# A change to a kernel

A Trainium2 kernel in raw Bass. Each change is traced through the code before it is run; then its result is given, and at the end why.

## The kernel

This version passes the check below. Parts that the changes do not touch are left out, as marked.

~~~python
from contextlib import ExitStack
import concourse.bass as bass
from concourse import mybir
ALU = mybir.AluOpType
ACT = mybir.ActivationFunctionType
F32 = mybir.dt.float32
F16 = mybir.dt.float16
BF16 = mybir.dt.bfloat16
I32 = mybir.dt.int32
U32 = mybir.dt.uint32
AX = mybir.AxisListType
PARAMS = ["time_decay", "time_first", "g1", "b1", "tmk", "tmv", "tmr", "g2", "b2", "cmk", "cmr"]
MIXES = ["tmk", "tmv", "tmr", "cmk"]
def rwkv_plus_expert_choice(nc, x, chan_cols, chan_rows, W_tm, W_cm, W_cp, Wr, br, W_up, b_up_t, W_down, b_down, out):
    B, T, C = x.shape
    E = Wr.shape[1]
    NGRP, _, F = W_up.shape
    EG = E // NGRP
    P = 128
    assert C == P and T == 4 * P and E == B and EG == 2
    Q = T // P
    NTOK = B * T
    NF = B * Q
    KTOP = NTOK // E
    NG = KTOP // P
    FJ = [min(P, F - P * j) for j in range((F + P - 1) // P)]
    NJ = W_cm.shape[1] // C
    TP = T + 2
    ROW = C + E
    PAIRS = B // 2
    LN_EPS, WKV_EPS, NEG_INF = 1e-5, 1e-8, -1e38
    LO, HI = 32, KTOP // 32
    TINY, SCALE = 2.0 ** -126, 2.0 ** 100
    EXP_STEPS = (64, 32, 16, 8, 4, 2, 1)
    MAN_BITS = 23
    TURN_STEPS = 7
    assert len(EXP_STEPS) == 7 and 1 + TURN_STEPS * (PAIRS - 1) + 1 == MAN_BITS
    CH = P // E
    W = NTOK // CH
    xn_rows = nc.dram_tensor("xn_rows", [NTOK, ROW], F32, kind="Internal").ap()
    y_base = nc.dram_tensor("y_base", [NTOK, C], F32, kind="Internal").ap()
# ... lines 42 to 46 left out
    with ctx:
        def sb(name, shape, dt=F32):
            return ctx.enter_context(nc.sbuf_tensor(name, shape, dt))
        def pb(name, shape, dt=F32):
            return ctx.enter_context(nc.psum_tensor(name, shape, dt))
        def sem(name):
            return ctx.enter_context(nc.semaphore(name))
        xtok = sb("xtok", [P, B, T])
        htok = sb("htok", [P, B, T])
        xT = sb("xT", [P, B, TP])
        kd = sb("kd", [P, B, T])
        st = sb("st", [P, B, TP])
        vb = sb("vb", [P, B, T])
        rb = sb("rb", [P, B, T])
        ca = sb("ca", [P, B, T])
        cb = sb("cb", [P, B, T])
# ... lines 63 to 65 left out
        negw = sb("negw", [P, 1])
        col = {n: par[:, i:i + 1] for i, n in enumerate(PARAMS)}
# ... lines 68 to 107 left out
        slot_lo = sb("slot_lo", [P, 2 * P], I32)
        hi16 = sb("hi16", [P, 2 * P], F16)
        lo16 = sb("lo16", [P, 2 * P], F16)
        centred = sb("centred", [P, 2 * P], F16)
        assert NTOK // 2 <= 2048
        oh_lo = xtok[:, :, :].rearrange("p b t -> p (b t)").bitcast(F16).rearrange("p (l n) -> p l n", l=LO)
        oh_hi = htok[:, :, :].rearrange("p b t -> p (b t)").bitcast(F16)[:, 0:HI * 2 * P]\
            .rearrange("p (h n) -> p h n", h=HI)
        idxf = sb("idxf", [LO, E * HI])
        idx = sb("idx", [P, E * NG], U32)
        gath = sb("gath", [P, E, NG, ROW])
        xt_flat = xtok[:, :, :].rearrange("p b t -> p (b t)")
        ht_flat = htok[:, :, :].rearrange("p b t -> p (b t)")
        n_x = 2 * KTOP
        xg = xt_flat[:, 0:n_x].rearrange("p (s n) -> p s n", s=2)
        yo = xt_flat[:, n_x:2 * n_x].rearrange("p (s k c) -> p s k c", s=2, k=NG)
        mid = ht_flat[:, 0:2 * len(FJ) * KTOP].rearrange("p (s j n) -> p s j n", s=2, j=len(FJ))
        tp = [pb("tp0", [P, T]), pb("tp1", [P, T])]
        mm = [pb("mm0", [P, T]), pb("mm1", [P, T])]
        mv_ps = pb("mv_ps", [P, T])
        moe = [pb("moe0", [P, T]), pb("moe1", [P, T])]
        small = pb("small", [P, T])
        lg = small[:, 0:NF * E].rearrange("p (f e) -> p f e", e=E)
        cps = small[:, NF * E:NF * E + 1]
        sel_ps = small[:, NF * E + 8:NF * E + 16]
        pt_ps = small[:, 0:W]
        sl_ps = tp[1]
        idx_ps = tp[0][0:LO, 0:E * HI].rearrange("l (e h) -> l e h", e=E)
        kvr_ps = [(mm[0], mm[1], mv_ps), (moe[0], moe[1], tp[1])]
        kk_ps = [mm[0], mm[1], small]
        x_loaded = [sem(f"x_loaded{b}") for b in range(B)]
        w_loaded = sem("w_loaded")
        late_loaded = sem("late_loaded")
        base_copied = sem("base_copied")
        pool_step = sem("pool_step")
        consts_ready = sem("consts_ready")
        dve_step = sem("dve_step")
        act_step = sem("act_step")
        weights_ready = sem("weights_ready")
        mv_ready = sem("mv_ready")
# ... lines 148 to 166 left out
        m_ready = sem("m_ready")
        ab_ready = sem("ab_ready")
        relu_ready = sem("relu_ready")
        abexp_ready = sem("abexp_ready")
        s_ready = sem("s_ready")
        lns_ready = sem("lns_ready")
        e_ready = sem("e_ready")
        eexp_ready = sem("eexp_ready")
        aa_ready = sem("aa_ready")
# ... lines 176 to 192 left out
        onehot_ready = sem("onehot_ready")
        idx_psum = sem("idx_psum")
        idx_ready = sem("idx_ready")
# ... lines 196 to 228 left out
        N_LOADS, N_LATE = 16 * len(loads), 16 * len(late)
        parts = [(0, 1), (2, 3, 4), (5, 6, 7)]
        rs_part = {b: n + 1 for n, mine in enumerate(parts) for b in mine}
        ORDER = [("ln", 0), ("ln", 1), ("ln", 2), ("ln", 3), ("eexp", 0), ("eexp", 1), ("eexp", 2), ("fetch", 0),
# ... lines 233 to 243 left out
        SPLIT_FROM = 5
# ... lines 245 to 250 left out
        def position(b):
            return (0 if b < 2 else len(EXP_STEPS) + 1 + TURN_STEPS * (b // 2 - 1)) + 3 * (b % 2)
        def rsqrt(engine, link, k, part):
            y, t, u = rs[:, 0:k, part], nt[:, 0:k, part], va[:, 0:k, part]
            link(engine.tensor_scalar(y.bitcast(I32), u.bitcast(I32), -0.5, float(0x5F3759DF), ALU.mult, ALU.add))
            for _ in range(3):
                link(engine.tensor_tensor(t, y, y, ALU.mult))
                link(engine.tensor_tensor(t, t, u, ALU.mult))
                link(engine.tensor_scalar(t, t, -0.5, 1.5, ALU.mult, ALU.add))
                link(engine.tensor_tensor(y, y, t, ALU.mult))
        block = ctx.enter_context(nc.Block())
        @block.sync
        def _(sp):
            def tiles(t, b):
                return t[:, b, :].rearrange("p (q c) -> p q c", q=Q)
# ... lines 266 to 272 left out
            with sp.Fori(0, PAIRS) as i:
                sp.wait_ge(xn_ready, i * 2 + 2)
                sp.dma_start(rows_v[:, bass.ts(i, 2 * Q), 0:C],
                             htok[:, bass.ts(i, 2), :].rearrange("p b (q c) -> p (b q) c", q=Q)).then_inc(rows_stored, 16)
            sp.wait_ge(prob_ready, 1)
            sp.dma_start(rows_v[:, :, C:ROW], prob[:, :, :]).then_inc(probs_stored, 16)
# ... lines 279 to 288 left out
            sp.wait_ge(out_stored, 16 * B)
            sp.wait_ge(rows_stored, 16 * PAIRS)
            sp.wait_ge(probs_stored, 16)
        @block.gpsimd
        def _(pool):
            n = [0]
            def link(ins):
                n[0] += 1
                ins.then_inc(pool_step, 1)
                pool.wait_ge(pool_step, n[0])
            g = nc.gpsimd
            g.memset(st[:, :, 0:1], NEG_INF)
# ... lines 301 to 316 left out
            for k, mine in enumerate(parts):
                pool.wait_ge(mv_ready, k + 1)
                part = slice(mine[0] * Q, (mine[-1] + 1) * Q)
                g.tensor_scalar(va[:, 0, part], mv[:, part, 1], 1.0, LN_EPS, ALU.mult, ALU.add)
# ... lines 321 to 323 left out
                g.tensor_scalar(nb[:, part], nb[:, part], -1.0, 0.0, ALU.mult, ALU.add).then_inc(rs_ready, 1)
            pool.wait_ge(w_loaded, N_LOADS)
            g.tensor_scalar(om[:, :], par[:, :], -1.0, 1.0, ALU.mult, ALU.add)
            g.tensor_scalar(negw[:, :], col["time_decay"], -1.0, 0.0, ALU.mult, ALU.add)
            g.tensor_scalar(wrow[:, :], wrow[:, :], col["time_decay"], None, ALU.mult)
            g.tensor_tensor(wtm[:, :], wtm[:, :], mixrow[:, 0:3, :].rearrange("p n c -> p (n c)"), ALU.mult)
            link(g.tensor_tensor(wcm[:, :].rearrange("p (j c) -> p j c", j=NJ), wcm[:, :].rearrange("p (j c) -> p j c", j=NJ),
                                 mixrow[:, 3:4, :].broadcast_to([P, NJ, C]), ALU.mult))
            pool.sem_inc(weights_ready, 1)
            pool.wait_ge(xp_ready, 1)
            pool.wait_ge(rows_stored, 16 * PAIRS)
            for b in range(B):
                link(g.tensor_scalar(htok[:, b, :], xT[:, b, 0:T], omc["tmr"], None, ALU.mult))
                pool.wait_ge(r_copied, b + 1)
                g.tensor_tensor(rb[:, b, :], rb[:, b, :], htok[:, b, :], ALU.add).then_inc(r_ready, 1)
            pool.wait_ge(probs_stored, 16)
            pool.wait_ge(base_copied, 16)
            pool.wait_ge(idx_ready, 1)
            def gather(e):
                for k in range(NG):
                    g.indirect_dma_start(out=gath[:, e, k, :], out_offset=None, in_=xn_rows[:, :],
                                         in_offset=bass.IndirectOffsetOnAxis(ap=idx[:, e * NG + k:e * NG + k + 1], axis=0),
                                         ).then_inc(gathered[e], 16)
            def scatter(e):
                s = e % 2
                pool.wait_ge(yo_ready, e + 1)
                for k in range(NG):
                    g.indirect_dma_start(out=y_base[:, :],
                                         out_offset=bass.IndirectOffsetOnAxis(ap=idx[:, e * NG + k:e * NG + k + 1], axis=0),
                                         in_=yo[:, s, k, :], in_offset=None, compute_op=ALU.add).then_inc(scattered[s], 16)
            def landed(e):
                pool.wait_ge(scattered[e % 2], 16 * NG * (e // 2 + 1))
                pool.sem_inc(yo_added, 1)
            ahead = 4
            gather(0)
            link(g.memset(mid[:, :, len(FJ) - 1, :], 1.0))
            pool.sem_inc(mid_ones, 1)
            for e in range(1, ahead):
                gather(e)
            for e in range(E):
                if e:
                    landed(e - 1)
                scatter(e)
                if e + ahead < E:
                    gather(e + ahead)
            landed(E - 1)
        @block.scalar
        def _(act):
            a = nc.scalar
            for dst, src in loads:
                act.dma_start(dst, src).then_inc(w_loaded, 16)
            a.preload_act_table_set("natural_log_exp_and_others")
            for b in range(B + 1):
                if b < B:
                    act.wait_ge(xT_psum, b + 1)
                    a.copy(xT[:, b, 1:T + 1], tp[b % 2][:, :]).then_inc(xT_ready, 1)
                if b == 0:
                    act.wait_ge(w_loaded, N_LOADS)
                else:
                    act.wait_ge(lgT_psum, b)
                    a.activation(rb[0:E, b - 1, :], mm[(b - 1) % 2][0:E, :], ACT.Identity, bias=brc[:, 0:1]).then_inc(lgT_ready, 1)
            def h_token_major(b):
                act.wait_ge(rs_ready, rs_part[b])
                act.wait_ge(x_loaded[b], 16)
                for q in range(Q):
                    f = b * Q + q
                    last = a.activation(vb[:, b, P * q:P * q + P], xtok[:, b, P * q:P * q + P], ACT.Identity,
                                        bias=nb[:, f:f + 1], scale=rs[:, 1, f:f + 1])
                last.then_inc(h_ready, 1)
            h_token_major(0)
            act.wait_ge(lmax_ready, 1)
            a.activation(prob[:, :, :], prob[:, :, :], ACT.Exp).then_inc(lexp_ready, 1)
            def h_channel_major(b):
                act.wait_ge(hT_psum, b + 1)
                a.activation(ca[:, b, :], tp[b == 1][:, :], ACT.Identity, bias=col["b1"], scale=col["g1"]).then_inc(hT_ready, 1)
            def copy_r(b):
                act.wait_ge(r_psum, b + 1)
                a.copy(rb[:, b, :], kvr_ps[b % 2][2][:, :]).then_inc(r_copied, 1)
            def abexp(i):
                act.wait_ge(ab_ready, i + 1)
                act.wait_ge(r_psum, 2 * i + 2)
                a.activation(ca[:, 2 * i:2 * i + 2, :], kd[:, 2 * i:2 * i + 2, :], ACT.Relu, bias=negw[:, 0:1]).then_inc(relu_ready, 1)
                act.wait_ge(relu_ready, i + 1)
                a.activation(ca[:, 2 * i:2 * i + 2, :], ca[:, 2 * i:2 * i + 2, :], ACT.Exp, scale=-1.0)
                a.activation(cb[:, 2 * i:2 * i + 2, :], cb[:, 2 * i:2 * i + 2, :], ACT.Exp).then_inc(abexp_ready, 1)
            h_channel_major(0)
            h_token_major(1)
            h_channel_major(1)
            for i in range(PAIRS):
                for b in (2 * i, 2 * i + 1):
                    copy_r(b)
                    if b + 2 < B:
                        h_token_major(b + 2)
                        h_channel_major(b + 2)
                abexp(i)
            def ln(i):
                act.wait_ge(s_ready, 2 * i + 2)
                a.activation(st[:, 2 * i:2 * i + 2, 0:T], st[:, 2 * i:2 * i + 2, 0:T], ACT.Ln,
                             bias=weps[:, 0:1]).then_inc(lns_ready, 1)
            def eexp(i):
                act.wait_ge(e_ready, i + 1)
                a.activation(ca[:, 2 * i:2 * i + 2, :], ca[:, 2 * i:2 * i + 2, :], ACT.Exp, scale=-1.0)
                a.activation(cb[:, 2 * i:2 * i + 2, :], cb[:, 2 * i:2 * i + 2, :], ACT.Exp).then_inc(eexp_ready, 1)
            def gates(i):
                act.wait_ge(e_ready, i + 1)
                if i == 0:
                    act.wait_ge(r_ready, B)
                a.activation(kd[:, 2 * i:2 * i + 2, :], kd[:, 2 * i:2 * i + 2, :], ACT.Sigmoid, bias=col["time_first"])
                a.activation(rb[:, 2 * i:2 * i + 2, :], rb[:, 2 * i:2 * i + 2, :], ACT.Sigmoid).then_inc(gates_ready, 1)
            def fetch(e):
                n = tp_turn["fetch", e]
                act.wait_ge(tp_filled, n + 1)
                a.copy(xg[:, e % 2, :], tp[n % 2][:, :]).then_inc(tp_copied, 1)
            def widen(e):
                if e == 0:
                    act.wait_ge(mid_ones, 1)
                    act.wait_ge(late_loaded, N_LATE)
                for j, fj in enumerate(FJ):
                    act.wait_ge(up_psum, e * len(FJ) + (j + 1))
                    a.activation(mid[0:fj, e % 2, j, :], moe[j % 2][0:fj, :], ACT.Silu,
                                 bias=bup[0:fj, e // EG, j:j + 1]).then_inc(mid_ready, 1)
            def narrow(e):
                act.wait_ge(down_psum, e + 1)
                if e >= 2:
                    act.wait_ge(yo_added, e - 1)
                for k in range(NG):
                    last = a.activation(yo[:, e % 2, k, :], moe[1][:, C * k:C * k + C], ACT.Copy,
                                        scale=gath[:, e, k, C + e:C + e + 1])
                last.then_inc(yo_ready, 1)
            def x1tok(i):
                for b in (2 * i, 2 * i + 1):
                    n = tp_turn["x1tok", b]
                    act.wait_ge(tp_filled, n + 1)
                    a.copy(ca[:, b, :], tp[n % 2][:, :]).then_inc(tp_copied, 1)
            def xn2T(i):
                for b in (2 * i, 2 * i + 1):
                    n = tp_turn["xn2T", b]
                    act.wait_ge(tp_filled, n + 1)
                    a.activation(rb[:, b, :], tp[n % 2][:, :], ACT.Identity, bias=col["b2"], scale=col["g2"])\
                        .then_inc(tp_copied, 1)
            def rr(i):
                act.wait_ge(z_ready, i + 1)
                a.activation(cb[:, 2 * i:2 * i + 2, :], cb[:, 2 * i:2 * i + 2, :], ACT.Sigmoid).then_inc(rr_ready, 1)
            def squares(b):
                for j in range(NJ):
                    if (b, j) not in act_squares:
                        continue
                    n, z = act_squares.index((b, j)), rel[:, b % 2, j, :]
                    act.wait_ge(kk_ready, b * NJ + (j + 1))
                    a.activation(z, z, ACT.Relu).then_inc(act_step, 1)
                    act.wait_ge(act_step, n + 1)
                    a.activation(z, z, ACT.Square).then_inc(sq_ready, 1)
            for kind, n in ORDER:
# ... lines 477 to 479 left out
        def _(dve):
# ... lines 481 to 483 left out
            def link(ins):
                per[0] += 1
                ins.then_inc(dve_step, 1)
                dve.wait_ge(dve_step, per[1] + (steps[0] + per[0]))
            def turn(i, size):
                steps[0] += per[0] if not isinstance(per[1], int) or per[1] == 0 else 0
                per[0], per[1] = 0, i * size
            def turned(size, turns):
                assert per[0] == size, (per[0], size)
                steps[0] += size * turns
                per[0], per[1] = 0, 0
            def statistics(t, b):
                for q in range(Q):
                    last = v.bn_stats(stats[:, b * Q + q, :], t[:, b, P * q:P * q + P])
                return last
            def aggregate(b):
                for q in range(Q):
                    last = v.bn_aggr(mv[:, b * Q + q, :], stats[:, b * Q + q, :])
                return last
            def normalise(dst, src, b, k):
                for q in range(Q):
                    f = b * Q + q
                    last = v.tensor_scalar(dst[:, b, P * q:P * q + P], src[:, b, P * q:P * q + P], mv[:, f, 0:1],
                                           rs[:, k, f:f + 1], ALU.subtract, ALU.mult)
                return last
            for n in range(len(parts) + 1):
                if n < len(parts):
# ... lines 511 to 513 left out
                    link(last)
                    for b in parts[n]:
                        last = aggregate(b)
                    last.then_inc(mv_ready, 1)
                if n >= 1:
                    dve.wait_ge(rs_ready, n)
                    for b in parts[n - 1]:
                        normalise(htok, xtok, b, 0).then_inc(xn_ready, 1)
            def mix(dst, b, name, psum, psum_sem, ready, first=0):
                dve.wait_ge(psum_sem, b + (1 + first))
                v.scalar_tensor_tensor(dst[:, b, :], xT[:, b, 0:T], omc[name], psum[:, :],
                                       ALU.mult, ALU.add).then_inc(ready, 1)
            def coefficients(i, ready):
                d = kd[:, bass.ts(i, 2), :]
                if ready is e_ready:
                    v.tensor_scalar(ca[:, bass.ts(i, 2), :], d, col["time_decay"], 0.0, ALU.subtract, ALU.max)
                v.tensor_scalar(cb[:, bass.ts(i, 2), :], d, col["time_decay"], 0.0, ALU.subtract, ALU.min)\
                    .then_inc(ready, 1)
            dve.wait_ge(logits_psum, B)
            link(v.tensor_reduce(rmax[:, :], lg, AX.X, ALU.max))
            v.tensor_tensor(prob[:, :, :], lg, rmax[:, :].unsqueeze(2).broadcast_to([P, NF, E]), ALU.subtract)\
                .then_inc(lmax_ready, 1)
            dve.wait_ge(xT_ready, B)
            v.tensor_copy(xT[:, :, 0:1], xT[:, :, 1:2]).then_inc(xp_ready, 1)
            dve.wait_ge(lexp_ready, 1)
            link(v.tensor_reduce(rmax[:, :], prob[:, :, :], AX.X, ALU.add))
            link(v.reciprocal(rmax[:, :], rmax[:, :]))
            v.tensor_tensor(prob[:, :, :], prob[:, :, :], rmax[:, :].unsqueeze(2).broadcast_to([P, NF, E]), ALU.mult)\
                .then_inc(prob_ready, 1)
            dve.wait_ge(prob_ready, 1)
            for h in range(2):
                last = v.tensor_scalar(pcl[:, h, :, :].rearrange("p e c -> p c e"), prob[:, h:NF:2, :], TINY, SCALE, ALU.max, ALU.mult)
            last.then_inc(pcl_ready, 1)
            def reach():
                with nc.allow_low_precision(reason="counts up to 256 are exact in bfloat16"):
                    v.tensor_scalar(hit[:, :], pE[:, :], cand[:, 0:1], 0.0, ALU.is_ge, ALU.add, accum_out=cnt[:, 0:1])\
                        .then_inc(cnt_ready, 1)
            def exponent_step(n):
                dve.wait_ge(count_psum, n + 1)
                h = EXP_STEPS[n] / 2
                if h >= 1:
                    link(v.tensor_scalar(ok[:, :], cps, KTOP - 0.5, 2.0 ** h - 2.0 ** -h, ALU.is_ge, ALU.mult))
                    link(v.scalar_tensor_tensor(cand[:, :], ok[:, :], 2.0 ** -h, cand[:, :], ALU.add, ALU.mult))
                    reach()
            def mantissa_step(n):
                dve.wait_ge(count_psum, n + len(EXP_STEPS) + 1)
                link(v.tensor_scalar(ok[:, :], cps, KTOP - 0.5, 0.5, ALU.is_ge, ALU.subtract))
                link(v.scalar_tensor_tensor(cand[:, :], ok[:, :], delta[:, 0:1], cand[:, :], ALU.mult, ALU.add))
                reach()
                v.tensor_scalar(delta[:, :], delta[:, :], 0.5, None, ALU.mult)
            def running_max(b):
                dve.wait_ge(k_ready, b + 1)
                v.tensor_tensor_scan(st[:, b, 1:T + 1], wrow[:, :], kd[:, b, :], NEG_INF,
                                     ALU.add, ALU.max).then_inc(m_ready, 1)
            def below_max(i):
                dve.wait_ge(m_ready, i * 2 + 2)
                link(v.tensor_tensor(kd[:, bass.ts(i, 2), :], kd[:, bass.ts(i, 2), :], st[:, bass.ts(i, 2), 0:T], ALU.subtract))
            def mix_k(b, s):
                mix(kd, b, "tmk", kvr_ps[s][0], k_psum, k_ready)
            def mix_v(b, s):
                mix(vb, b, "tmv", kvr_ps[s][1], v_psum, v_ready)
            dve.wait_ge(xp_ready, 1)
            v.memset(cand[:, :], TINY * SCALE * 2.0 ** EXP_STEPS[0])
            dve.wait_ge(weights_ready, 1)
            dve.wait_ge(pE_psum, 1)
            link(v.tensor_copy(pE[:, :], pt_ps))
            dve.sem_inc(pE_ready, 1)
            reach()
            for b in range(2):
                mix_k(b, b)
                exponent_step(3 * b)
                mix_v(b, b)
                exponent_step(3 * b + 1)
                running_max(b)
                exponent_step(3 * b + 2)
            below_max(0)
            exponent_step(6)
            link(v.tensor_scalar(ok[:, :], cps, KTOP - 0.5, 0.5, ALU.is_ge, ALU.mult))
            link(v.scalar_tensor_tensor(cand[:, :], ok[:, :], 0.5, cand[:, :], ALU.add, ALU.mult))
            link(v.tensor_scalar(delta[:, :], cand[:, :], 0.5, None, ALU.mult))
            link(v.tensor_scalar(cand[:, :], cand[:, :], 1.5, None, ALU.mult))
            reach()
            coefficients(0, ab_ready)
            mantissa_step(0)
            with dve.Fori(1, PAIRS) as i:
                turn(i - 1, 2 * TURN_STEPS + 1)
                for s in range(2):
                    b = i * 2 + s
                    mix_k(b, s)
                    mantissa_step(i * TURN_STEPS + (3 * s + 1 - TURN_STEPS))
                    mix_v(b, s)
                    mantissa_step(i * TURN_STEPS + (3 * s + 2 - TURN_STEPS))
                    running_max(b)
                    mantissa_step(i * TURN_STEPS + (3 * s + 3 - TURN_STEPS))
                below_max(i)
                mantissa_step(i * TURN_STEPS)
                coefficients(i, ab_ready)
            turned(2 * TURN_STEPS + 1, PAIRS - 1)
            dve.wait_ge(count_psum, len(EXP_STEPS) + MAN_BITS)
            link(v.tensor_scalar(ok[:, :], cps, KTOP - 0.5, 1.0, ALU.is_ge, ALU.subtract))
            link(v.scalar_tensor_tensor(cand[:, :], ok[:, :], delta[:, 0:1], cand[:, :], ALU.mult, ALU.add))
            def exp_sum(b):
                dve.wait_ge(abexp_ready, b // 2 + 1)
                v.tensor_tensor_scan(st[:, b, 1:T + 1], ca[:, b, :], cb[:, b, :], 1.0, ALU.mult, ALU.add)\
                    .then_inc(s_ready, 1)
            with nc.allow_low_precision(reason="counts up to 256 are exact in bfloat16"):
                v.tensor_scalar(gt[:, :], pE[:, :], cand[:, 0:1], 0.0, ALU.is_gt, ALU.add, accum_out=gtc[:, 0:1])
                v.tensor_scalar(eq[:, :], pE[:, :], cand[:, 0:1], 0.0, ALU.is_equal, ALU.add, accum_out=eqc[:, 0:1])\
                    .then_inc(ties_ready, 1)
            link(v.memset(st[:, :, 0:1], 1.0))
            dve.wait_ge(ties_ready, 1)
            link(v.tensor_tensor_scan(rank[:, :], onesw[:, :], eq[:, :], 0.0, ALU.mult, ALU.add))
            dve.wait_ge(ties_psum, 1)
            link(v.tensor_scalar(need[:, :], sel_ps[:, 0:1], -1.0, float(KTOP), ALU.mult, ALU.add))
            link(v.tensor_tensor(need[:, :], need[:, :], sel_ps[:, 1:2], ALU.subtract))
            link(v.scalar_tensor_tensor(eq[:, :], rank[:, :], need[:, 0:1], eq[:, :], ALU.is_le, ALU.mult))
            link(v.tensor_tensor(gt[:, :], gt[:, :], eq[:, :], ALU.add))
            link(v.tensor_tensor_scan(rank[:, :], onesw[:, :], gt[:, :], 0.0, ALU.mult, ALU.add))
            v.tensor_copy(selc[:, :], rank[:, W - 1:W]).then_inc(selc_ready, 1)
            exp_sum(0)
            dve.wait_ge(selc_psum, 1)
            link(v.tensor_copy(need[:, :], sel_ps[:, 2:3]))
            v.scalar_tensor_tensor(eq[:, :], rank[:, :], need[:, 0:1], gt[:, :], ALU.add, ALU.mult).then_inc(slot_ready, 1)
            exp_sum(1)
            dve.wait_ge(slot_psum, 1)
            link(v.tensor_scalar(slot[:, :], sl_ps[:, 0:2 * P], -1.0, None, ALU.add))
            v.tensor_scalar(slot_hi[:, :], slot[:, :], 5, None, ALU.arith_shift_right)
            link(v.tensor_scalar(slot_lo[:, :], slot[:, :], LO - 1, None, ALU.bitwise_and))
            v.tensor_copy(hi16[:, :], slot_hi[:, :])
            link(v.tensor_copy(lo16[:, :], slot_lo[:, :]))
            dve.wait_ge(rows_stored, 16 * PAIRS)
            dve.wait_ge(h_ready, B)
            dve.wait_ge(r_ready, B)
            for h in range(HI):
                last = v.tensor_scalar(oh_hi[:, h, :], hi16[:, :], float(h), None, ALU.is_equal)
            link(last)
            v.tensor_tensor(oh_hi[:, :, :], oh_hi[:, :, :], centred[:, :].unsqueeze(1).broadcast_to([P, HI, 2 * P]), ALU.mult)
            for l in range(LO):
                last = v.tensor_scalar(oh_lo[:, l, :], lo16[:, :], float(l), None, ALU.is_equal)
            last.then_inc(onehot_ready, 1)
            for b in range(2, B):
                exp_sum(b)
            def above_state(i):
                dve.wait_ge(lns_ready, i + 1)
                link(v.tensor_tensor(kd[:, bass.ts(i, 2), :], kd[:, bass.ts(i, 2), :], st[:, bass.ts(i, 2), 0:T], ALU.subtract))
                coefficients(i, e_ready)
            above_state(0)
            dve.wait_ge(idx_psum, 1)
            f_v = idxf[:, :].rearrange("l (e h) -> l e h", e=E)
            link(v.tensor_scalar(f_v, idx_ps, float(NTOK // 2), None, ALU.add))
            f_g = idxf[:, :].rearrange("l (n j) -> l n j", j=P // LO)
            for j in range(P // LO):
                last = v.tensor_copy(idx[LO * j:LO * j + LO, :], f_g[:, :, j])
            last.then_inc(idx_ready, 1)
            with dve.Fori(1, PAIRS) as i:
                turn(i - 1, 1)
                above_state(i)
            turned(1, PAIRS - 1)
            dve.wait_ge(lns_ready, PAIRS)
            link(v.memset(st[:, :, 0:1], 0.0))
            with dve.Fori(0, PAIRS) as i:
                turn(i, 1)
                dve.wait_ge(eexp_ready, i + 1)
                link(v.tensor_tensor(cb[:, bass.ts(i, 2), :], cb[:, bass.ts(i, 2), :], vb[:, bass.ts(i, 2), :], ALU.mult))
                for s in range(2):
                    b = i * 2 + s
                    v.tensor_tensor_scan(st[:, b, 1:T + 1], ca[:, b, :], cb[:, b, :], 0.0, ALU.mult, ALU.add)\
                        .then_inc(aa_ready, 1)
            turned(1, PAIRS)
            def attended(i):
                pr = slice(2 * i, 2 * i + 2)
                dve.wait_ge(gates_ready, i + 1)
                dve.wait_ge(aa_ready, i * 2 + 2)
                y, aa, x1 = ca[:, pr, :], st[:, pr, 0:T], xT[:, pr, 1:T + 1]
                link(v.tensor_tensor(y, vb[:, pr, :], aa, ALU.subtract))
                link(v.tensor_tensor(y, y, kd[:, pr, :], ALU.mult))
                link(v.tensor_tensor(y, y, aa, ALU.add))
                link(v.tensor_tensor(y, y, rb[:, pr, :], ALU.mult))
                link(v.tensor_tensor(x1, y, x1, ALU.add))
                v.tensor_copy(xT[:, pr, 0:1], xT[:, pr, T:T + 1]).then_inc(x1_ready, 1)
            def normalise_x1(i):
                mine = (2 * i, 2 * i + 1)
                for b in mine:
                    dve.wait_ge(tp_copied, tp_turn["x1tok", b] + 1)
                    last = statistics(ca, b)
                link(last)
                for b in mine:
                    last = aggregate(b)
                link(last)
                part = slice(mine[0] * Q, (mine[-1] + 1) * Q)
                link(v.tensor_scalar(va[:, 0, part], mv[:, part, 1], LN_EPS, None, ALU.add))
                rsqrt(v, link, 1, part)
                for b in mine:
                    normalise(ca, ca, b, 0).then_inc(xn2_ready, 1)
            def mix_terms(i):
                pr = slice(2 * i, 2 * i + 2)
                xp = xT[:, pr, 0:T]
                v.tensor_scalar(kd[:, pr, :], xp, omc["cmk"], None, ALU.mult)
                link(v.tensor_scalar(cb[:, pr, :], xp, omc["cmr"], None, ALU.mult))
            def receptance(i):
                pr = slice(2 * i, 2 * i + 2)
                dve.wait_ge(tp_copied, tp_turn["xn2T", 2 * i + 1] + 1)
                v.scalar_tensor_tensor(cb[:, pr, :], rb[:, pr, :], col["cmr"], cb[:, pr, :], ALU.mult, ALU.add)\
                    .then_inc(z_ready, 1)
            def square(b, j):
                z = rel[:, b % 2, j, :]
                dve.wait_ge(kk_ready, NJ * b + j + 1)
                v.scalar_tensor_tensor(z, z, 0.0, z, ALU.max, ALU.mult).then_inc(dve_sq_ready, 1)
            def hidden(b):
                if b >= 2:
                    dve.wait_ge(vv_psum, b - 1)
                for j in range(NJ):
                    n = NJ * b + j
                    dve.wait_ge(kk_psum, n + 1)
                    v.tensor_tensor(rel[:, b % 2, j, :], kk_ps[n % 3][:, :], kd[:, b, :], ALU.add).then_inc(kk_ready, 1)
                    if (b, j - 1) in dve_squares:
                        square(b, j - 1)
                if (b, NJ - 1) in dve_squares:
                    square(b, NJ - 1)
            def x2(b):
                dve.wait_ge(vv_psum, b + 1)
                dve.wait_ge(rr_ready, b // 2 + 1)
                link(v.tensor_tensor(st[:, b, 0:T], mv_ps[:, :], cb[:, b, :], ALU.mult))
                v.tensor_tensor(st[:, b, 0:T], st[:, b, 0:T], xT[:, b, 1:T + 1], ALU.add).then_inc(x2_ready, 1)
            def result(b):
                dve.wait_ge(x2tok_psum, b + 1)
                dve.wait_ge(base_loaded[b % 2], 16 * (b // 2 + 1))
                v.tensor_tensor(xtok[:, b, :], xtok[:, b, :], moe[b % 2][:, :], ALU.add).then_inc(res_ready, 1)
# ... lines 742 to 750 left out
        def _(pe):
            t = nc.tensor
            def wait(s, value):
                if value > 0:
                    pe.wait_ge(s, value)
            pe.wait_ge(consts_ready, 1)
            def logits(b):
                if b == 0:
                    pe.wait_ge(w_loaded, N_LOADS)
                wait(xT_ready, b + 1)
                wait(lgT_ready, b - 1)
                t.matmul(mm[b % 2][0:E, :], wr[:, :], xT[:, b, 1:T + 1], start=True, stop=True).then_inc(lgT_psum, 1)
            def logits_token_major(b):
                wait(lgT_ready, b + 1)
                for q in range(Q):
                    last = t.transpose(lg[:, Q * b + q, :], rb[0:E, b, P * q:P * q + P], ident[0:E, 0:E])
                last.then_inc(logits_psum, 1)
# ... lines 768 to 778 left out
            def h_transposed(b):
                wait(h_ready, b + 1)
                wait(hT_ready, 1 if b == 2 else b if b > 2 else 0)
                for q in range(Q):
                    last = t.transpose(tp[b == 1][:, P * q:P * q + P], vb[:, b, P * q:P * q + P], ident[:, :])
                last.then_inc(hT_psum, 1)
            def kvr(b, n):
                ready, done = ((k_ready, k_psum), (v_ready, v_psum), (r_copied, r_psum))[n]
                wait(hT_ready, b + 1)
                wait(ready, b - 1)
                t.matmul(kvr_ps[b % 2][n][:, :], wtm[:, C * n:C * n + C], ca[:, b, :], start=True, stop=True).then_inc(done, 1)
            h_transposed(0)
            pe.wait_ge(weights_ready, 1)
            kvr(0, 0)
            pe.wait_ge(pcl_ready, 1)
            for h in range(2):
                last = t.transpose(pt_ps[:, P * h:P * h + P], pcl[:, h, :, :].rearrange("p e c -> p (e c)"), ident[:, :])
            last.then_inc(pE_psum, 1)
            pe.wait_ge(pE_ready, 1)
            start = {0: -1} | {b: max(position(b) - 3, 2) for b in range(1, B)}
            for n in range(len(EXP_STEPS) + MAN_BITS):
                pe.wait_ge(cnt_ready, n + 1)
                t.matmul(cps, same[:, :], cnt[:, :], start=True, stop=True).then_inc(count_psum, 1)
                for b in range(B):
                    if b and n == start[b] - 2:
                        h_transposed(b)
                    if 0 <= n - start[b] < 3:
                        kvr(b, n - start[b])
            pe.wait_ge(ties_ready, 1)
            t.matmul(sel_ps[:, 0:1], same[:, :], gtc[:, :], start=True, stop=True)
            t.matmul(sel_ps[:, 1:2], earlier[:, :], eqc[:, :], start=True, stop=True).then_inc(ties_psum, 1)
            pe.wait_ge(selc_ready, 1)
            t.matmul(sel_ps[:, 2:3], earlier[:, :], selc[:, :], start=True, stop=True).then_inc(selc_psum, 1)
            pe.wait_ge(slot_ready, 1)
            pe.wait_ge(r_copied, B)
            for h in range(2):
                last = t.transpose(sl_ps[:, P * h:P * h + P], eq[:, P * h:P * h + P], ident[:, :])
            last.then_inc(slot_psum, 1)
            pe.wait_ge(onehot_ready, 1)
            for e in range(E):
                for f in range(NF):
                    n = (f % 2) * P + e * CH + f // 2
                    last = t.matmul(idx_ps[:, e, :], oh_lo[:, :, n], oh_hi[:, :, n],
                                    start=(f == 0), stop=(f == NF - 1))
            last.then_inc(idx_psum, 1)
            def transposed(kind, b, src):
                n = tp_turn[kind, b]
                wait(tp_copied, n - 1)
                for q in range(Q):
                    last = t.transpose(tp[n % 2][:, P * q:P * q + P], src[:, P * q:P * q + P], ident[:, :])
                last.then_inc(tp_filled, 1)
            def fetch(e):
                pe.wait_ge(gathered[e], 16 * NG)
                if e < 2:
                    pe.wait_ge(idx_ready, 1)
                n = tp_turn["fetch", e]
                wait(tp_copied, n - 1)
                for k in range(NG):
                    last = t.transpose(tp[n % 2][:, P * k:P * k + P], gath[:, e, k, 0:C], ident[:, :])
                last.then_inc(tp_filled, 1)
            def widen(e):
                if e == 0:
                    pe.wait_ge(late_loaded, N_LATE)
                wait(tp_copied, tp_turn["fetch", e] + 1)
                for j, fj in enumerate(FJ):
                    if j == 0:
                        wait(mid_ready, len(FJ) * e)
                    if j == 1:
                        wait(yo_ready, e)
                    if j == 2:
                        wait(mid_ready, len(FJ) * e + 1)
                    t.matmul(moe[j % 2][0:fj, :], wup[:, e // EG, P * j:P * j + fj], xg[:, e % 2, :],
                             start=True, stop=True).then_inc(up_psum, 1)
            def narrow(e):
                wait(mid_ready, len(FJ) * (e + 1))
                for k in range(NG):
                    for j, fj in enumerate(FJ):
                        rows = fj + (j == len(FJ) - 1)
                        last = t.matmul(moe[1][:, C * k:C * k + C], mid[0:rows, e % 2, j, P * k:P * k + P],
                                        wdn[0:rows, e, j, :], start=(j == 0), stop=(j == len(FJ) - 1))
                last.then_inc(down_psum, 1)
            def x1tok(i):
                pe.wait_ge(x1_ready, i + 1)
                for b in (2 * i, 2 * i + 1):
                    transposed("x1tok", b, xT[:, b, 1:T + 1])
            def xn2T(i):
                for b in (2 * i, 2 * i + 1):
                    pe.wait_ge(xn2_ready, b + 1)
                    transposed("xn2T", b, ca[:, b, :])
            def up(b):
                wait(tp_copied, tp_turn["xn2T", b] + 1)
                for j in range(NJ):
                    n = NJ * b + j
                    wait(kk_ready, n - 2)
                    t.matmul(kk_ps[n % 3][:, :], wcm[:, C * j:C * j + C], rb[:, b, :], start=True, stop=True).then_inc(kk_psum, 1)
            def down(b):
                wait(x2_ready, b)
                for j in range(NJ):
                    if (b, j) in act_squares:
                        wait(sq_ready, act_squares.index((b, j)) + 1)
                    else:
                        wait(dve_sq_ready, dve_squares.index((b, j)) + 1)
                    last = t.matmul(mv_ps[:, :], wcp[:, j, :], rel[:, b % 2, j, :], start=(j == 0), stop=(j == NJ - 1))
                last.then_inc(vv_psum, 1)
            def x2tok(b):
                pe.wait_ge(x2_ready, b + 1)
                wait(yo_ready, E)
                wait(res_ready, b - 1)
                for q in range(Q):
                    last = t.transpose(moe[b % 2][:, P * q:P * q + P], st[:, b, P * q:P * q + P], ident[:, :])
                last.then_inc(x2tok_psum, 1)
# ... lines 890 to 892 left out
def kernel(**inputs):
# ... lines 894 to 909 left out
    for name, a in laid_out.items():
        a = _np.ascontiguousarray(a)
        arrays[f"in_{name}"] = a
        args.append(nc.dram_tensor(f"in_{name}", a.shape, _mybir.dt.from_np(a.dtype), kind="ExternalInput").ap())
    shape = laid_out["x"].shape
    args.append(nc.dram_tensor("out_0", shape, _mybir.dt.float32, kind="ExternalOutput").ap())
# ... lines 916 to 919 left out
~~~

## The check

Each version is built for the chip and then run in the instruction-level simulator with its race detector on. The run must end, and the outputs must be finite and agree with the reference within bounds. A version can fail by a data race, a semaphore race, a deadlock, NaN or inf, wrong values, a read of memory that it has not written, or a refusal by the build. The simulator fills memory that was never written with NaN and refuses most reads of bytes that still belong to an earlier tile.

## Change 1, to the kernel above

~~~diff
--- before.py
+++ after.py
@@ -132,7 +132,7 @@
         sel_ps = small[:, NF * E + 8:NF * E + 16]
         pt_ps = small[:, 0:W]
         sl_ps = tp[1]
-        idx_ps = tp[0][0:LO, 0:E * HI].rearrange("l (e h) -> l e h", e=E)
+        idx_ps = mv_ps[0:LO, 0:E * HI].rearrange("l (e h) -> l e h", e=E)
         kvr_ps = [(mm[0], mm[1], mv_ps), (moe[0], moe[1], tp[1])]
         kk_ps = [mm[0], mm[1], small]
         x_loaded = [sem(f"x_loaded{b}") for b in range(B)]
@@ -365,6 +365,8 @@
                     landed(e - 1)
                 scatter(e)
                 if e + ahead < E:
+                    if e + ahead == E // 2:
+                        pool.wait_ge(idx_ready, 2)
                     gather(e + ahead)
             landed(E - 1)
         @block.scalar
@@ -402,10 +404,12 @@
             def abexp(i):
                 act.wait_ge(ab_ready, i + 1)
                 act.wait_ge(r_psum, 2 * i + 2)
-                a.activation(ca[:, 2 * i:2 * i + 2, :], kd[:, 2 * i:2 * i + 2, :], ACT.Relu, bias=negw[:, 0:1]).then_inc(relu_ready, 1)
+                a.activation(ca[:, 2 * i:2 * i + 2, :], kd[:, 2 * i:2 * i + 2, :], ACT.Relu, bias=negw[:, 0:1])
+                a.activation(cb[:, 2 * i:2 * i + 2, :], kd[:, 2 * i:2 * i + 2, :], ACT.Relu, bias=col["time_decay"],
+                             scale=-1.0).then_inc(relu_ready, 1)
                 act.wait_ge(relu_ready, i + 1)
                 a.activation(ca[:, 2 * i:2 * i + 2, :], ca[:, 2 * i:2 * i + 2, :], ACT.Exp, scale=-1.0)
-                a.activation(cb[:, 2 * i:2 * i + 2, :], cb[:, 2 * i:2 * i + 2, :], ACT.Exp).then_inc(abexp_ready, 1)
+                a.activation(cb[:, 2 * i:2 * i + 2, :], cb[:, 2 * i:2 * i + 2, :], ACT.Exp, scale=-1.0).then_inc(abexp_ready, 1)
             h_channel_major(0)
             h_token_major(1)
             h_channel_major(1)
@@ -523,12 +527,11 @@
                 dve.wait_ge(psum_sem, b + (1 + first))
                 v.scalar_tensor_tensor(dst[:, b, :], xT[:, b, 0:T], omc[name], psum[:, :],
                                        ALU.mult, ALU.add).then_inc(ready, 1)
-            def coefficients(i, ready):
+            def coefficients(i):
                 d = kd[:, bass.ts(i, 2), :]
-                if ready is e_ready:
-                    v.tensor_scalar(ca[:, bass.ts(i, 2), :], d, col["time_decay"], 0.0, ALU.subtract, ALU.max)
+                v.tensor_scalar(ca[:, bass.ts(i, 2), :], d, col["time_decay"], 0.0, ALU.subtract, ALU.max)
                 v.tensor_scalar(cb[:, bass.ts(i, 2), :], d, col["time_decay"], 0.0, ALU.subtract, ALU.min)\
-                    .then_inc(ready, 1)
+                    .then_inc(e_ready, 1)
             dve.wait_ge(logits_psum, B)
             link(v.tensor_reduce(rmax[:, :], lg, AX.X, ALU.max))
             v.tensor_tensor(prob[:, :, :], lg, rmax[:, :].unsqueeze(2).broadcast_to([P, NF, E]), ALU.subtract)\
@@ -567,7 +570,8 @@
                                      ALU.add, ALU.max).then_inc(m_ready, 1)
             def below_max(i):
                 dve.wait_ge(m_ready, i * 2 + 2)
-                link(v.tensor_tensor(kd[:, bass.ts(i, 2), :], kd[:, bass.ts(i, 2), :], st[:, bass.ts(i, 2), 0:T], ALU.subtract))
+                v.tensor_tensor(kd[:, bass.ts(i, 2), :], kd[:, bass.ts(i, 2), :], st[:, bass.ts(i, 2), 0:T], ALU.subtract)\
+                    .then_inc(ab_ready, 1)
             def mix_k(b, s):
                 mix(kd, b, "tmk", kvr_ps[s][0], k_psum, k_ready)
             def mix_v(b, s):
@@ -593,10 +597,9 @@
             link(v.tensor_scalar(delta[:, :], cand[:, :], 0.5, None, ALU.mult))
             link(v.tensor_scalar(cand[:, :], cand[:, :], 1.5, None, ALU.mult))
             reach()
-            coefficients(0, ab_ready)
             mantissa_step(0)
             with dve.Fori(1, PAIRS) as i:
-                turn(i - 1, 2 * TURN_STEPS + 1)
+                turn(i - 1, 2 * TURN_STEPS)
                 for s in range(2):
                     b = i * 2 + s
                     mix_k(b, s)
@@ -607,8 +610,7 @@
                     mantissa_step(i * TURN_STEPS + (3 * s + 3 - TURN_STEPS))
                 below_max(i)
                 mantissa_step(i * TURN_STEPS)
-                coefficients(i, ab_ready)
-            turned(2 * TURN_STEPS + 1, PAIRS - 1)
+            turned(2 * TURN_STEPS, PAIRS - 1)
             dve.wait_ge(count_psum, len(EXP_STEPS) + MAN_BITS)
             link(v.tensor_scalar(ok[:, :], cps, KTOP - 0.5, 1.0, ALU.is_ge, ALU.subtract))
             link(v.scalar_tensor_tensor(cand[:, :], ok[:, :], delta[:, 0:1], cand[:, :], ALU.mult, ALU.add))
@@ -644,27 +646,46 @@
             dve.wait_ge(rows_stored, 16 * PAIRS)
             dve.wait_ge(h_ready, B)
             dve.wait_ge(r_ready, B)
-            for h in range(HI):
-                last = v.tensor_scalar(oh_hi[:, h, :], hi16[:, :], float(h), None, ALU.is_equal)
-            link(last)
-            v.tensor_tensor(oh_hi[:, :, :], oh_hi[:, :, :], centred[:, :].unsqueeze(1).broadcast_to([P, HI, 2 * P]), ALU.mult)
-            for l in range(LO):
-                last = v.tensor_scalar(oh_lo[:, l, :], lo16[:, :], float(l), None, ALU.is_equal)
-            last.then_inc(onehot_ready, 1)
-            for b in range(2, B):
+            def experts_half(t, g):
+                return t.rearrange("p (l n) -> p l n", l=2)[:, :, P // 2 * g:P // 2 * (g + 1)]
+            def one_hot_hi(g):
+                for h in range(HI):
+                    last = v.tensor_scalar(experts_half(oh_hi[:, h, :], g), experts_half(hi16[:, :], g), float(h), None,
+                                           ALU.is_equal)
+                link(last)
+                oh = oh_hi.rearrange("p h (l n) -> p h l n", l=2)
+                for l in range(2):
+                    half = slice(P // 2 * g, P // 2 * (g + 1))
+                    v.tensor_tensor(oh[:, :, l, half], oh[:, :, l, half],
+                                    centred[:, P * l:P * l + P][:, half].unsqueeze(1).broadcast_to([P, HI, P // 2]), ALU.mult)
+            def one_hot_lo(g):
+                for l in range(LO):
+                    last = v.tensor_scalar(experts_half(oh_lo[:, l, :], g), experts_half(lo16[:, :], g), float(l), None,
+                                           ALU.is_equal)
+                last.then_inc(onehot_ready, 1)
+            def indices(g):
+                dve.wait_ge(idx_psum, g + 1)
+                f_v = idxf[:, :].rearrange("l (e h) -> l e h", e=E)[:, E // 2 * g:E // 2 * (g + 1), :]
+                link(v.tensor_scalar(f_v, idx_ps[:, E // 2 * g:E // 2 * (g + 1), :], float(NTOK // 2), None, ALU.add))
+                f_g = idxf[:, :].rearrange("l (n j) -> l n j", j=P // LO)
+                half = slice(E * NG // 2 * g, E * NG // 2 * (g + 1))
+                for j in range(P // LO):
+                    last = v.tensor_copy(idx[LO * j:LO * j + LO, half], f_g[:, half, j])
+                last.then_inc(idx_ready, 1)
+            one_hot_hi(0)
+            one_hot_lo(0)
+            one_hot_hi(1)
+            exp_sum(2)
+            indices(0)
+            one_hot_lo(1)
+            for b in range(3, B):
                 exp_sum(b)
             def above_state(i):
                 dve.wait_ge(lns_ready, i + 1)
                 link(v.tensor_tensor(kd[:, bass.ts(i, 2), :], kd[:, bass.ts(i, 2), :], st[:, bass.ts(i, 2), 0:T], ALU.subtract))
-                coefficients(i, e_ready)
+                coefficients(i)
             above_state(0)
-            dve.wait_ge(idx_psum, 1)
-            f_v = idxf[:, :].rearrange("l (e h) -> l e h", e=E)
-            link(v.tensor_scalar(f_v, idx_ps, float(NTOK // 2), None, ALU.add))
-            f_g = idxf[:, :].rearrange("l (n j) -> l n j", j=P // LO)
-            for j in range(P // LO):
-                last = v.tensor_copy(idx[LO * j:LO * j + LO, :], f_g[:, :, j])
-            last.then_inc(idx_ready, 1)
+            indices(1)
             with dve.Fori(1, PAIRS) as i:
                 turn(i - 1, 1)
                 above_state(i)
@@ -814,13 +835,15 @@
             for h in range(2):
                 last = t.transpose(sl_ps[:, P * h:P * h + P], eq[:, P * h:P * h + P], ident[:, :])
             last.then_inc(slot_psum, 1)
-            pe.wait_ge(onehot_ready, 1)
             for e in range(E):
+                if e % (E // 2) == 0:
+                    pe.wait_ge(onehot_ready, e // (E // 2) + 1)
                 for f in range(NF):
                     n = (f % 2) * P + e * CH + f // 2
                     last = t.matmul(idx_ps[:, e, :], oh_lo[:, :, n], oh_hi[:, :, n],
                                     start=(f == 0), stop=(f == NF - 1))
-            last.then_inc(idx_psum, 1)
+                if e % (E // 2) == E // 2 - 1:
+                    last.then_inc(idx_psum, 1)
             def transposed(kind, b, src):
                 n = tp_turn[kind, b]
                 wait(tp_copied, n - 1)
@@ -829,8 +852,6 @@
                 last.then_inc(tp_filled, 1)
             def fetch(e):
                 pe.wait_ge(gathered[e], 16 * NG)
-                if e < 2:
-                    pe.wait_ge(idx_ready, 1)
                 n = tp_turn["fetch", e]
                 wait(tp_copied, n - 1)
                 for k in range(NG):
~~~

### Trace

1. The hunks in diff order.
 - `idx_ps` moves from bank `tp[0]` to bank `mv_ps`.
 - Pool gains `pool.wait_ge(idx_ready, 2)` before `gather(E // 2)`.
 - `abexp` on ACT now also makes `cb` from `kd` with Relu, and Exp of `cb` takes `scale=-1.0`.
 - `coefficients` loses its `ready` argument and always writes `ca` and `cb`.
 - `below_max` increments `ab_ready` instead of linking.
 - The calls with `ab_ready` go, and the turn size becomes `2 * TURN_STEPS`.
 - One-hot building, index conversion, `onehot_ready`, `idx_psum` and `idx_ready` are split into two expert halves (`oh_hi` in `htok`, `oh_lo` in `xtok`, `idxf`, `idx`).
 - PE waits and signals per half.
 - PE `fetch` loses its `idx_ready` wait.

2. Sizes: `parts` names batches 0 to 7, so B = E = 8 and PAIRS = 4. T = 512, Q = 4, NTOK = 4096, KTOP = 512, NG = 4, HI = 16, CH = 16, W = 256, NF = 32.

3. Does the new bank collide? `mv_ps` last held r for even batches, and PE passes `pe.wait_ge(r_copied, B)` before the slot transposes and index matmuls. Half 0 is read by DVE in `link(v.tensor_scalar(f_v, idx_ps...` after `idx_psum` 1. PE starts half 1 only at `onehot_ready` 2, posted by `one_hot_lo(1)`, which follows that linked read. `down(0)` needs squares that come from `hidden`, behind `indices(1)` on DVE. The accumulation groups run one after another, so each `start` clears bits only of finished groups. The bank is ordered.

4. Is the arithmetic in `abexp` right? The old `cb` was min(d - w, 0), with w = `time_decay`, then Exp. The new one is Relu(w - d) = -min(d - w, 0), then Exp with -1.0. These are equal. `col["time_decay"]` is a loaded [P,1] column, like `col["b1"]` used as a bias, and ACT has passed `w_loaded`. The increment of `relu_ready` sits on the second Relu. The Trainium skill's PSUM page states that the ScalarE queue is strict FIFO, and ACT waits on that increment before Exp, so both Relu results are covered.

5. Does dropping the link in `below_max` leave a hazard? `exp_sum` writes `st` only after `abexp_ready`, which follows `ab_ready`. The memset `st[:, :, 0:1]` to 1.0 comes after linked mantissa operations issued later than the last `below_max`. `above_state` rewrites `kd` after `lns_ready`, behind both Relu reads on ACT. Links per turn: seven mantissa steps times 2 = 14, plus none from `below_max`, giving 14 = `2 * TURN_STEPS`. The assert in `turned` holds.

6. Do the halves agree in index? PE uses `n = (f % 2) * P + e * CH + f // 2`. For e = 0 the columns run 0..15, for e = 3 they run 48..63, and e = 4 starts at 64. `experts_half` takes 64g..64g+63 of each 128 block, so experts 0..3 are g = 0 and 4..7 are g = 1. `idx` columns `half` are 0..15 and 16..31; expert 3 ends at 3*4+3 = 15. `idxf` row: expert e occupies 16 values, that is four n of j = 4, which matches. The shapes [P,16,64] of the product and of the broadcast agree.

7. Can it deadlock? `idx_ready` 2 needs `above_state(0)`, hence `lns_ready` 1, hence `exp_sum(0)` and `exp_sum(1)`, which come earlier on DVE. `idx_psum` 2 needs `onehot_ready` 2, also earlier. ACT's `eexp(0)` to `eexp(2)` come before `fetch` 0 in `ORDER`; they need `e_ready` 1 to 3, which DVE supplies after `indices(1)` without needing a gather. For e = 0, `e + ahead` = 4 = E // 2, so Pool waits for 2 just before the first gather that uses half 1. No cycle shows in the printed lines.

8. What did the old single `idx_ready` protect besides `idx`? Formerly it followed all 256 index matmuls, so it also released `oh_hi` and `oh_lo`. Both alias buffers that are reused: `oh_lo` is all of `xtok`, and `oh_hi` is `htok` flat columns 0 to 16*256/2 - 1 = 2047 in fp32 units. Each reuser needs a check.

9. `xg` and `yo` in `xtok`: the first writer is ACT's `fetch(0)`, which in `ORDER` follows `eexp` 2. That needs `e_ready` 3 from DVE's loop after `indices(1)`, which waited `idx_psum` 2. PE has finished with `oh_lo` by then, so this reuse is closed.

10. `mid` in `htok`: Pool runs `pool.wait_ge(idx_ready, 1)`, `gather(0)`, then `link(g.memset(mid[:, :, len(FJ) - 1, :], 1.0))`. The added `pool.wait_ge(idx_ready, 2)` comes much later, inside the loop after `scatter(0)`. The memset therefore runs after half 0 only. For s = 0 it covers fp32 columns (len(FJ)-1)*512 to len(FJ)*512 - 1. F is not shown; with len(FJ) = 3 that is 1024..1535. Since `mid` must fit in the 4096 columns, len(FJ) is at most 4, and every value from 1 to 4 gives a range inside 0..2047. That range is four values of h in `oh_hi`, all 256 columns of each.

11. Who still uses those bytes? DVE wrote half 1 in `one_hot_hi(1)`, before `indices(0)`, so the write is ordered before `idx_ready` 1. The reads are not. After `indices(0)` DVE still issues the 32 operations of `one_hot_lo(1)`, and only then can PE pass `onehot_ready` 2 and read `oh_hi[:, :, n]` for experts 4..7. Pool waits for nothing of PE beyond half 0, and PE waits for nothing of Pool here. Do Pool's other waits help? `base_copied` and `probs_stored` concern DRAM transfers, not PE's half 1. `gather(0)` is only issued, and its completion, even if awaited, would not involve half 1.

12. Consequence: the memset and PE's half 1 reads touch the same bytes with no ordering. The memset will probably land first and replace one-hot entries by the halves of fp32 1.0 (0x0000 and 0x3F80), spoiling the indices of experts 4..7. The race itself exists on every schedule.

13. Remaining: PE's `fetch` without `idx_ready`. `gathered[e]` is raised by gathers issued after `idx_ready`, and the DVE read of `sl_ps` precedes that, so `tp[1]` is safe; `tp[0]` no longer holds `idx_ps`.

14. Weighing: banks, counts, halves and arithmetic hold. The fault is the early release of `htok` to Pool's `mid` memset while PE still has to read `oh_hi` for experts 4..7. Wrong indices could follow, but the unordered pair is what the race detector should meet first. The forecast is a data race in SBUF.

Verdict before the run: it fails with a data race (chance of passing: 5 in 100).

### Result

The version failed with a data race.

~~~text
RaceCondition: Single-core race (core 0)
READ(htok) without proper synchronization with prior op WRITE(htok) which is Pool instruction #93, but this READ is only synchronized with Pool instructions through #88.
Prior Instruction I-335 :  PL Memset out=[dt.float32@htok_set+1024:[[4096, 128], [1536, 2], [1, 512]]] mode=Const constant=1065353216  update:S[pool_step]++1
Current Instruction I-2490 :  PE Matmult wait:S[onehot_ready]>=2 out=[dt.float32@mv_ps_set+64:[[512, 32], [1, 16]]] in=[dt.float16@htok_set+64:[[8192, 128], [256, 16]], dt.float16@xtok_set+64:[[8192, 128], [256, 32]]] start_tensor_calc=True stop_tensor_calc=False tile_size=(128, 32) tile_position=(0, 0) 
~~~

## Trying a fix

Steps 10 to 12 found this: I-335 is the `mid` memset at `htok` column 1024, Pool #93, and I-2490 is PE's read for expert 4 after `onehot_ready` 2. The memset needs `idx_ready` 2; gathers 1 to 3 use half 0 and can precede that wait.

~~~diff
--- before.py
+++ after.py
@@ -357,8 +357,9 @@
             ahead = 4
             gather(0)
+            for e in range(1, ahead):
+                gather(e)
+            pool.wait_ge(idx_ready, 2)
             link(g.memset(mid[:, :, len(FJ) - 1, :], 1.0))
             pool.sem_inc(mid_ones, 1)
-            for e in range(1, ahead):
-                gather(e)
             for e in range(E):
                 if e:
@@ -366,6 +367,4 @@
                 scatter(e)
                 if e + ahead < E:
-                    if e + ahead == E // 2:
-                        pool.wait_ge(idx_ready, 2)
                     gather(e + ahead)
             landed(E - 1)
~~~

`idx_ready` 2 follows `idx_psum` 2, hence every index matmul, so the memset comes after all reads of `oh_hi`. The moved wait still precedes `gather(4)`. No cycle appears: DVE needs only `lns_ready` 1 from ACT's `ln(0)`, ahead of `widen(0)`, which waits for `mid_ones`. The remaining risk is a left-out line, such as a late load, that likely relied on the old single release. Chance of passing: 86 in 100.

The patched version passed the check.

The run confirms that holding the memset for `idx_ready` 2 cures the race; it was not run on a chip. Gathers 0 to 3 still need half 0 alone; the memset, and so `mid_ones`, waits for half 1. Its overlap with half 1 was the fault itself. Hunk 2 was not tested alone. "The memset needs `idx_ready` 2" is too strict: `idx_psum` 2 would release `oh_hi`. "DVE needs only `lns_ready` 1" is false: `exp_sum` also waits for `abexp_ready`, up to 4, posted before `ln(0)`. The late load was a guess.

## Why change 1 failed

The deciding rule is from the code and the message: no semaphore orders the pair. In the passing kernel the single `idx_ready` followed all 256 index matmuls, which protected the same memset. The Trainium skill's architecture page calls unsynchronised access by independent engines a real hazard, so a chip could spoil the indices of experts 4..7 (not run).

The trace in hindsight. The forecast was right, by the real cause; steps 10 and 11 decided it. Step 7 has one slip: it says DVE supplies `e_ready` 1 to 3 after `indices(1)`, but `above_state(0)` posts 1 before it, and only 2 and 3 follow it. Its conclusion and step 9, which needs 3, are unaffected.

Step 10 left len(FJ) open because F is not printed; the message's step of 1536 between the two `s` settles it at 3. Its constant 1065353216 is 0x3F800000, as step 12 split it. The landing order in step 12 was a guess; the message lists the memset as the prior operation, which settles it for the simulator only. Steps 7 and 9 rest on the printed part of `ORDER`. The trace named no second fault, and the patched version passed without another showing.

To carry over. When one completion signal is split into halves, list every buffer the old signal released, aliases included, and check that each later writer is ordered after every read of the bytes it overwrites, whichever half makes that read.
